# A change to a kernel

A Trainium2 kernel in raw Bass. Each change is traced through the code before it is run; then its result is given, and at the end why.

## The inputs

From the reference program:

~~~python
kernel_name = 'mk_gnn_preln_d2_gnn_r32_8e1ee1'
~~~

The reference program's inputs, by name, type and shape:

~~~text
x: float32 [256, 512]
src: int32 [4096]
dst: int32 [4096]
edge_attr_20: float32 [4096, 20]
edge_attr_4: float32 [4096, 4]
edge_weight: float32 [4096]
L0_gnn_weight: float32 [512, 512]
L0_gnn_bias: float32 [512]
L1_gnn_w_in2f_s: float32 [128, 32]
L1_gnn_w_in2f_v: float32 [128, 32]
L1_gnn_W1: float32 [20, 32]
L1_gnn_b1: float32 [32]
L1_gnn_W2: float32 [32, 192]
L1_gnn_b2: float32 [192]
L1_gnn_w_f2o1_s: float32 [64, 128]
L1_gnn_w_f2o1_v: float32 [64, 128]
L1_gnn_w_f2o2_s: float32 [128, 128]
L1_gnn_w_f2o2_v: float32 [128, 128]
~~~

## The kernel

This version passes the check below. Parts that the changes do not touch are left out, as marked.

~~~python
from contextlib import ExitStack
import math
import concourse.bass as bass
from concourse import mybir
P = 128
F32 = mybir.dt.float32
F32R = mybir.dt.float32r
BF16 = mybir.dt.bfloat16
I32 = mybir.dt.int32
ALU = mybir.AluOpType
ACT = mybir.ActivationFunctionType
NODES = 256
FEAT = 512
EDGES = 4096
B = FEAT // 4
F = 32
RADIAL = 20
NCH = NODES // P
KCH = FEAT // P
GROUPS = 4
CHUNKS = EDGES // (GROUPS * P)
TILES = GROUPS * CHUNKS
GLEN = EDGES // GROUPS
LN_EPS = 1e-5
H_SCALE = 1.0 / math.sqrt(B) / math.sqrt(2 * F)
IS3 = 1.0 / math.sqrt(3.0)
OUT_SCALE = 1.0 / math.sqrt(B)
# ... lines 28 to 34 stand in the diff
        def sem(name):
            return ctx.enter_context(nc.semaphore(name))
        bank = [ctx.enter_context(nc.psum_tensor(f"bank{i}", [P, 512], F32)) for i in range(8)]
        count_ps = [bank[0][:, 0:NODES], bank[1][:, 0:NODES]]
        h0t_ps = [bank[2][:], bank[3][:]]
        y_ps = [bank[4][:], bank[5][:]]
        z_ps = [bank[6][:], bank[7][:]]
        adj_ps = [bank[2][:, 0:NODES], bank[3][:, 0:NODES]]
        conv_ps = [bank[0][:], bank[1][:]]
        h1t_ps = [bank[2][:], bank[3][:]]
        h_ps = bank[4][:, 0:NCH * P]
        fil_ps = [bank[6][:], bank[7][:]]
        gath_ps = [bank[2][:], bank[3][:]]
        agg_ps = [bank[0][:, 0:NODES], bank[1][:, 0:NODES]]
# ... lines 49 to 54 stand in the diff
        ident = ident_wide[:, P:2 * P]
# ... lines 56 to 72 stand in the diff
        DT = sb("DT", [P, NCH, EDGES], BF16)
        stats = sb("stats", [P, NCH, 6])
# ... lines 75 to 95 stand in the diff
        z_abs = sb("z_abs", [P, GLEN])
# ... lines 97 to 117 stand in the diff
        t_abs, t_exp, t_ln, t_pos = (z_pos[:, i * NODES:(i + 1) * NODES] for i in range(4))
        os1 = sb("os1", [P, NODES])
# ... lines 120 to 145 stand in the diff
        block = ctx.enter_context(nc.Block())
        @block.sync
# ... lines 148 to 169 stand in the diff
                           allow_small_or_imprecise_dtypes=True).then_inc(iota_ready, 1)
            nc.gpsimd.memset(ident_wide[:], 0.0).then_inc(ident0, 1)
            pool.wait_ge(ident0, 1)
            nc.gpsimd.affine_select(out=ident_wide[:], in_=ident_wide[:], compare_op=ALU.not_equal, fill=1.0,
                                    base=P, pattern=[[-1, 3 * P]], channel_multiplier=1).then_inc(ident_ready, 1)
            nc.gpsimd.iota(node_id[:], [[P, NCH]], base=0, channel_multiplier=1,
                           allow_small_or_imprecise_dtypes=True).then_inc(iota_ready, 1)
            pool.wait_ge(ident_ready, 1)
# ... lines 178 to 199 stand in the diff
                nc.gpsimd.tensor_tensor(hid[:, cols], z_abs[:, cols], z_pos[:, cols], ALU.add).then_inc(hid_ready, 1)
            pool.wait_ge(in_bias, 16)
            pool.wait_ge(in_x, 16)
            pool.wait_ge(stats_done, NCH)
# ... lines 204 to 211 stand in the diff
            act.wait_ge(negmean_ready, 1)
            for c in range(NCH):
# ... lines 214 to 220 stand in the diff
            for n in range(2):
                cols = slice(512 * n, 512 * n + 512)
                act.wait_ge(z_done, n + 1)
                nc.scalar.activation(z_abs[:, cols], z_ps[n], ACT.Abs, bias=b1).then_inc(z_abs_ready, 1)
                nc.scalar.activation(z_pos[:, cols], z_ps[n], ACT.Relu, bias=b1).then_inc(z_free, 1)
                act.wait_ge(z_abs_ready, n + 1)
                nc.scalar.activation(z_abs[:, cols], z_abs[:, cols], ACT.Exp, scale=-1.0).then_inc(z_exp_ready, 1)
# ... lines 228 to 255 stand in the diff
                nc.scalar.copy(M_hi[:, k % 2], M[:, k % 2]).then_inc(mhi_ready, 1)
            act.wait_ge(scat_done, CHUNKS)
            nc.scalar.copy(agg_sb[:, 0], agg_ps[0]).then_inc(agg_ready, 1)
            act.wait_ge(os1_done, 1)
            nc.scalar.activation(t_abs, os1_ps, ACT.Abs).then_inc(t_abs_ready, 1)
            act.wait_ge(t_abs_ready, 1)
            nc.scalar.activation(t_exp, t_abs, ACT.Exp, scale=-1.0).then_inc(t_exp_ready, 1)
            act.wait_ge(t_exp_ready, 1)
            nc.scalar.activation(t_ln, t_exp, ACT.Ln, bias=half[:], scale=0.5).then_inc(t_ln_ready, 1)
        @block.vector
# ... lines 266 to 272 stand in the diff
            dve.wait_ge(stats_done, NCH)
            for c in range(NCH):
# ... lines 275 to 289 stand in the diff
            dve.wait_ge(adjsum_done, 1)
            dve.wait_ge(ident_ready, 1)
            for c in range(NCH):
                nc.vector.scalar_tensor_tensor(out=adj[:, c], in0=adj_ps[c], scalar=1.0,
                                               in1=ident_wide[:, P - P * c:3 * P - P * c], op0=ALU.min, op1=ALU.add,
                                               accum_out=degs[:, c:c + 1]).then_inc(adj_ready, 1)
# ... lines 296 to 344 stand in the diff
            dve.wait_ge(h_done, 2)
            for c in range(NCH):
                nc.vector.tensor_scalar(H[:, c], h_ps[:, c * P:(c + 1) * P], rstd1[:, c:c + 1], H_SCALE, ALU.mult,
                                        ALU.mult).then_inc(H_ready, 1)
# ... lines 349 to 351 left out
            nc.vector.tensor_tensor(H_rest[:], H[:], H_part[:, 0], ALU.subtract).then_inc(H_rest_ready, 1)
            dve.wait_ge(H_rest_ready, 1)
# ... lines 354 to 374 stand in the diff
                gath = gath_ps[b].rearrange("p (t c f) -> p t c f", t=GROUPS, c=4)
                dve.wait_ge(gath_done, k + 1)
                dve.wait_ge(qw_ready, 2 * k + 2)
                if k >= 2:
                    dve.wait_ge(mlo_ready, k - 1)
                nc.vector.tensor_tensor(dot3, gath[:, :, 1:4], QW[:, ts, 1:4, F:2 * F], ALU.mult).then_inc(dot_step, 1)
                nc.vector.tensor_tensor(M[:, b, :, 0:8:2], gath[:, :, 0:1].to_broadcast([P, GROUPS, 4, F]),
                                        QW[:, ts, :, 0:F], ALU.mult).then_inc(m_ready, 1)
                nc.vector.tensor_tensor(M[:, b, :, 3:8:2], gath[:, :, 1:4],
                                        QW[:, ts, 0:1, F:2 * F].to_broadcast([P, GROUPS, 3, F]),
                                        ALU.mult).then_inc(m_ready, 1)
                dve.wait_ge(dot_step, 2 * k + 1)
                nc.vector.tensor_tensor(dot2, dot3[:, :, 0], dot3[:, :, 1], ALU.add).then_inc(dot_step, 1)
                dve.wait_ge(dot_step, 2 * k + 2)
                nc.vector.tensor_tensor(M[:, b, :, 1], dot2, dot3[:, :, 2], ALU.add).then_inc(m_ready, 1)
            def low_parts(k):
                b = k % 2
                dve.wait_ge(mhi_ready, k + 1)
                if k >= 2:
                    dve.wait_ge(scat_done, k - 1)
# ... lines 395 to 401 stand in the diff
            dve.wait_ge(scat_done, CHUNKS)
            nc.vector.tensor_copy(agg_sb[:, 1], agg_ps[1]).then_inc(agg_ready, 1)
            dve.wait_ge(t_abs_ready, 1)
            nc.vector.tensor_scalar(t_pos, os1_ps, 0.0, None, ALU.max).then_inc(t_pos_ready, 1)
            dve.wait_ge(t_pos_ready, 1)
            dve.wait_ge(t_ln_ready, 1)
            nc.vector.tensor_tensor(os1[:], t_ln, t_pos, ALU.add).then_inc(os1_ready, 1)
            for c in range(NCH):
# ... lines 410 to 448 stand in the diff
                nc.tensor.matmul(adj_ps[c], ident_b[:], count_b[:, c], start=True, stop=False)
                for j in range(NCH):
                    last = nc.tensor.matmul(adj_ps[c][:, j * P:(j + 1) * P], count_b[:, j, c * P:(c + 1) * P],
# ... lines 452 to 477 stand in the diff
                pe.wait_ge(h1_ready, c + 1)
                for n in range(4):
# ... lines 480 to 487 stand in the diff
                                            h1t[:, c, n * P:(n + 1) * P], w, start=True, stop=True)
                last.then_inc(h_done, 1)
            def gather(k):
                if k == 0:
                    pe.wait_ge(H_part_ready, 3)
                    pe.wait_ge(dt_ready, 2)
                if k == CHUNKS // 2:
                    pe.wait_ge(dt_ready, 2 * NCH)
                if k >= 2:
                    pe.wait_ge(m_ready, 3 * (k - 1))
                for g in range(GROUPS):
                    t = k * GROUPS + g
                    for n in range(3 * NCH):
                        c, part = n % NCH, n // NCH
                        last = nc.tensor.matmul(gath_ps[k % 2][:, g * P:(g + 1) * P], DT[:, c, t * P:(t + 1) * P],
                                                H_part[:, part, c], start=n == 0, stop=n == 3 * NCH - 1)
                last.then_inc(gath_done, 1)
            def scatter(k):
                pe.wait_ge(mhi_ready, k + 1)
                pe.wait_ge(sr_ready, k + 1)
                for part in (M_hi, M_lo):
                    if part is M_lo:
                        pe.wait_ge(mlo_ready, k + 1)
                    for g in range(GROUPS):
                        t = k * GROUPS + g
                        for half_ in range(2):
                            rows = part[:, k % 2, g, 4 * half_:4 * half_ + 4].rearrange("p m f -> p (m f)")
                            last = nc.tensor.matmul(agg_ps[half_], rows, S_r[:, t],
                                                    start=t == 0 and part is M_hi,
# ... lines 517 to 529 stand in the diff
            pe.wait_ge(o2s_ready, 1)
            for c in range(NCH):
# ... lines 532 to 543 stand in the diff
        a = np.asarray(a)
        a = a.reshape((GROUPS, CHUNKS, P) + a.shape[1:])
        a = np.moveaxis(a, (2, 1, 0), (0, 1, 2))
        return np.ascontiguousarray(a.reshape((P, TILES) + a.shape[3:]))
    src, dst = np.asarray(i["src"]), np.asarray(i["dst"])
    w1 = np.asarray(i["L1_gnn_W1"])
    w1_diag = np.zeros((GROUPS * RADIAL, P), w1.dtype)
    for g in range(GROUPS):
# ... lines 552 to 557 stand in the diff
    pack[:, W_IN_V:W_IN_V + F] = i["L1_gnn_w_in2f_v"]
    pack[:, W_O1VT:W_O1VT + P] = np.tile(np.asarray(i["L1_gnn_w_f2o1_v"]).T, (1, 2))
    pack[:, W_O2V:W_O2V + P] = i["L1_gnn_w_f2o2_v"]
    pack[:, W_O2S:W_O2S + P] = i["L1_gnn_w_f2o2_s"]
    pack[0:2 * F, W_O1S:W_O1S + P] = i["L1_gnn_w_f2o1_s"]
    pack[:, W_B1] = np.tile(np.asarray(i["L1_gnn_b1"]), GROUPS)
    return {
        "x": np.asarray(i["x"]),
        "idx": np.concatenate([tiles(src), tiles(dst)], axis=1),
        "dst_row": dst.reshape(GROUPS, CHUNKS, P).transpose(1, 0, 2).reshape(1, EDGES),
# ... lines 568 to 574 stand in the diff
        "gcn_b": np.asarray(i["L0_gnn_bias"]).reshape(1, FEAT),
    }
def kernel(**inputs):
    import numpy as np
# ... lines 579 to 591 left out
~~~

## The check

Each version is built for the chip and then run in the instruction-level simulator with its race detector on. The run must end, and the outputs must be finite and agree with the reference within bounds. A version can fail by a data race, a semaphore race, a deadlock, NaN or inf, wrong values, a read of memory that it has not written, or a refusal by the build. The simulator fills memory that was never written with NaN and refuses most reads of bytes that still belong to an earlier tile. The race detector takes semaphore waits and drains, with what follows from them, as order. Queue order serves between TensorE's matmuls and transposes, except in the row-tile case below; on another engine it does not order a compute instruction's write after an earlier compute instruction's read, whatever the distance. It also counts as data races, when nothing orders them, two engines on one PSUM bank and 32-partition quadrant, reads included; two matmuls from different row tiles of one tiling mode into one bank and quadrant; and two Pool instructions in which different Q7 cores both read or both write the same 16 partitions, the cores being counted from each operand's start partition. A wait on an engine's compute instruction covers its earlier compute instructions. Most reads of SBUF or PSUM bytes last written under another tensor's name are refused, padding included.

## Change 1, to the kernel above

~~~diff
--- before.py
+++ after.py
@@ -28,7 +28,7 @@
 W_IN_S, W_IN_V, W_O1VT, W_O2V, W_O2S, W_O1S, W_B1 = 0, 32, 64, 192, 320, 448, 576
 W_PACK = 577
 FIL_ORDER = (0, 3, 2, 1)
-def gnn_kernel(nc, x, idx, dst_row, edge_cols, radial, w1_diag, w2_rep, b2_row, w_pack, gcn_w, gcn_b, out):
+def gnn_kernel(nc, x, idx, dst_row, edge_cols, radial, w1_diag, w2_diag, b2_row, w_pack, gcn_w, gcn_b, out):
     with ExitStack() as ctx:
         def sb(name, shape, dt=F32):
             return ctx.enter_context(nc.sbuf_tensor(name, shape, dt))
@@ -49,6 +49,7 @@
         wvv_ps = bank[5][:, 0:P]
         os1_ps = bank[4][:, 0:NODES]
         fin_ps = [bank[6][:], bank[7][:]]
+        os2_ps = bank[5][:, 0:NODES]
         iota_b = sb("iota_b", [P, NODES], BF16)
         node_id = sb("node_id", [P, NCH])
         ident_wide = sb("ident_wide", [P, 3 * P])
@@ -56,17 +57,15 @@
         ident_b = sb("ident_b", [P, P], BF16)
         ones3 = sb("ones3", [3, P], BF16)
         idx_i = sb("idx_i", [P, 2 * TILES], I32)
-        idx_f = sb("idx_f", [P, 2 * TILES])
-        dst_low = sb("dst_low", [P, EDGES // 2], I32)
+        idx_b = sb("idx_b", [P, 2 * TILES, 2], BF16)
         edge_sb = sb("edge_sb", [P, 5 * TILES])
         w1_sb = sb("w1_sb", [GROUPS * RADIAL, P])
-        w2_sb = sb("w2_sb", [P, 4 * F])
         b2_sb = sb("b2_sb", [3, 4 * F])
         wp = sb("wp", [P, W_PACK])
-        gw = sb("gw", [P, KCH, FEAT])
+        gw_hi = sb("gw_hi", [P, KCH, FEAT], F32R)
+        gw_lo = sb("gw_lo", [P, KCH, FEAT], F32R)
         bias_sb = sb("bias_sb", [P, FEAT])
         x_sb = sb("x_sb", [P, NCH, FEAT])
-        dst_high = gw[:].rearrange("p k n -> p (k n)").bitcast(I32)
         S = sb("S", [P, TILES, NODES], BF16)
         D = sb("D", [P, TILES, NODES], BF16)
         S_r = sb("S_r", [P, TILES, NODES], F32R)
@@ -75,21 +74,25 @@
         mv = sb("mv", [P, NCH, 2])
         negmean = sb("negmean", [P, NCH])
         h0 = sb("h0", [P, NCH, FEAT])
-        h0t = sb("h0t", [P, NCH, FEAT])
+        h0t_hi = sb("h0t_hi", [P, NCH, FEAT], F32R)
+        h0t_lo = sb("h0t_lo", [P, NCH, FEAT], F32R)
         count_b = sb("count_b", [P, NCH, NODES], BF16)
-        adj = sb("adj", [P, NCH, NODES])
+        adj = sb("adj", [P, NCH, NODES], F32R)
         degs = sb("degs", [P, 2 * NCH])
         roots = sb("roots", [P, 2 * NCH])
         rsq = sb("rsq", [P, 2 * NCH])
-        y_s = sb("y_s", [P, NCH, FEAT])
+        y_hi = sb("y_hi", [P, NCH, FEAT], F32R)
+        y_lo = sb("y_lo", [P, NCH, FEAT], F32R)
         x1 = sb("x1", [P, NCH, FEAT])
         stats1 = sb("stats1", [P, NCH, 6])
         mv1 = sb("mv1", [P, NCH, 2])
-        negmean1 = sb("negmean1", [P, NCH])
+        sum1 = sb("sum1", [P, NCH])
+        mean1 = sb("mean1", [P, NCH])
         var1 = sb("var1", [P, NCH])
         std1 = sb("std1", [P, NCH])
         rstd1 = sb("rstd1", [P, NCH])
-        h1, h1t = h0, h0t
+        h1 = h0
+        h1t = sb("h1t", [P, NCH, FEAT])
         H = sb("H", [P, NCH, P])
         H_rest = sb("H_rest", [P, NCH, P])
         H_part = sb("H_part", [P, 3, NCH, P], BF16)
@@ -97,21 +100,26 @@
         radial_sb = z_abs[0:GROUPS * RADIAL]
         z_pos = sb("z_pos", [P, GLEN])
         hid = sb("hid", [P, GLEN])
-        w2_diag = sb("w2_diag", [P, GROUPS * 4 * F])
-        b2_s = sb("b2_s", [3, 4 * F])
-        b2_rest = sb("b2_rest", [3, 2, 4 * F])
+        w2_sb = sb("w2_sb", [P, GROUPS * 4 * F])
+        b2_rest = sb("b2_rest", [3, 4 * F])
         b2_part = sb("b2_part", [3, 3, 4 * F], BF16)
-        b2_acc = sb("b2_acc", [3, 2, 4 * F])
+        b2_row_part = sb("b2_row_part", [3, 3, 4 * F], BF16)
+        b2_sum = sb("b2_sum", [3, 4 * F])
         b2_sel = sb("b2_sel", [3, GROUPS, 4 * F], BF16)
         q = sb("q", [P, TILES, 4])
         QW = sb("QW", [P, TILES, 4, 2 * F])
+        fil_sb = sb("fil_sb", [P, 2, 512])
+        early = QW[:].rearrange("p t c f -> p (t c f)")
+        gw = early[:, 0:2048].rearrange("p (k n) -> p k n", k=KCH)
+        dst_b = early[:, 2048:4096].bitcast(BF16)
+        dst_all = early[:, 4096:8192].bitcast(I32)
         free = D[:].rearrange("p t n -> p (t n)").bitcast(F32)
         M = free[:, 0:2048].rearrange("p (b t m f) -> p b t m f", b=2, t=GROUPS, m=8)
         dot3 = free[:, 2048:2432].rearrange("p (t c f) -> p t c f", t=GROUPS, c=3)
         dot2 = free[:, 2432:2560].rearrange("p (t f) -> p t f", t=GROUPS)
         out_sb = free[:, 2560:3584].rearrange("p (c f) -> p c f", c=NCH)
-        M_hi = sb("M_hi", [P, 2, GROUPS, 8, F], F32R)
-        M_lo = sb("M_lo", [P, 2, GROUPS, 8, F], F32R)
+        M_hi, M_lo = (part[:].rearrange("p k n -> p (k n)").rearrange("p (b t m f) -> p b t m f", b=2, t=GROUPS, m=8)
+                      for part in (gw_hi, gw_lo))
         wvv = sb("wvv", [P, 3, P])
         o2s = sb("o2s", [P, P])
         agg_sb = sb("agg_sb", [P, 2, NODES])
@@ -120,26 +128,26 @@
         half = sb("half", [P, 1])
         half_ready = sem("half_ready")
         in_idx, in_x, in_edge, in_radial, in_w1 = map(sem, ("in_idx", "in_x", "in_edge", "in_radial", "in_w1"))
-        in_gw, in_pack, in_w2, in_b2, in_bias, in_dst = map(sem, ("in_gw", "in_pack", "in_w2", "in_b2", "in_bias", "in_dst"))
-        out_done, in_dst_high = sem("out_done"), sem("in_dst_high")
+        in_gw, in_gw2, in_pack, in_w2, in_b2, in_bias, in_dst = map(sem, ("in_gw", "in_gw2", "in_pack", "in_w2", "in_b2", "in_bias", "in_dst"))
+        out_done = sem("out_done")
         iota_ready, ident0, ident_ready, identb_ready = map(sem, ("iota_ready", "ident0", "ident_ready", "identb_ready"))
-        idxf_ready, onehots_ready, dt_ready, sr_ready = map(sem, ("idxf_ready", "onehots_ready", "dt_ready", "sr_ready"))
+        idxb_ready, onehots_ready, dt_ready, sr_ready = map(sem, ("idxb_ready", "onehots_ready", "dt_ready", "sr_ready"))
         stats_done, mv_done, negmean_ready, h0_ready = map(sem, ("stats_done", "mv_done", "negmean_ready", "h0_ready"))
-        h0t_done, h0t_ready, y_done, counts_done = map(sem, ("h0t_done", "h0t_ready", "y_done", "counts_done"))
+        h0t_done, h0t_ready, h0t_lo_ready, gw_hi_ready, gw_lo_ready, y_done, counts_done = map(sem, ("h0t_done", "h0t_ready", "h0t_lo_ready", "gw_hi_ready", "gw_lo_ready", "y_done", "counts_done"))
         count_ready, adjsum_done, adj_ready, degs_ready = map(sem, ("count_ready", "adjsum_done", "adj_ready", "degs_ready"))
-        roots_ready, rsq_ready, ys_ready, conv_done = map(sem, ("roots_ready", "rsq_ready", "ys_ready", "conv_done"))
+        roots_ready, rsq_ready, yhi_ready, ylo_ready, conv_done = map(sem, ("roots_ready", "rsq_ready", "yhi_ready", "ylo_ready", "conv_done"))
         xb_ready, x1_ready, stats1_done, mv1_done = map(sem, ("xb_ready", "x1_ready", "stats1_done", "mv1_done"))
         negmean1_ready, var1_ready, std1_ready, rstd1_ready = map(sem, ("negmean1_ready", "var1_ready", "std1_ready", "rstd1_ready"))
         h1_ready, h1t_done, h1t_ready, h_done = map(sem, ("h1_ready", "h1t_done", "h1t_ready", "h_done"))
         H_ready, H_rest_ready, H_part_ready = map(sem, ("H_ready", "H_rest_ready", "H_part_ready"))
         z_done, z_abs_ready, z_exp_ready, z_ln_ready, z_free = map(sem, ("z_done", "z_abs_ready", "z_exp_ready", "z_ln_ready", "z_free"))
-        hid_ready, w2_zeroed, w2_ready, b2_step, b2_ready = map(sem, ("hid_ready", "w2_zeroed", "w2_ready", "b2_step", "b2_ready"))
+        hid_ready, b2_step, b2_ready, dstb_ready, filsb_ready, sum1_ready, o1s_ready = map(sem, ("hid_ready", "b2_step", "b2_ready", "dstb_ready", "filsb_ready", "sum1_ready", "o1s_ready"))
         q_ready, fil_done, qw_ready = map(sem, ("q_ready", "fil_done", "qw_ready"))
         gath_done, gath_used, dot_step, m_ready, mhi_ready, mlo_ready, scat_done = map(
             sem, ("gath_done", "gath_used", "dot_step", "m_ready", "mhi_ready", "mlo_ready", "scat_done"))
         wvv_zeroed, wvv_done, wvv_ready, o2s_ready, agg_ready, os1_done = map(sem, ("wvv_zeroed", "wvv_done", "wvv_ready", "o2s_ready", "agg_ready", "os1_done"))
-        t_abs_ready, t_exp_ready, t_ln_ready, t_pos_ready, os1_ready, fin_done, out_ready = map(
-            sem, ("t_abs_ready", "t_exp_ready", "t_ln_ready", "t_pos_ready", "os1_ready", "fin_done", "out_ready"))
+        t_abs_ready, t_exp_ready, t_ln_ready, t_pos_ready, os1_ready, fin_done, os2_done, out_ready = map(
+            sem, ("t_abs_ready", "t_exp_ready", "t_ln_ready", "t_pos_ready", "os1_ready", "fin_done", "os2_done", "out_ready"))
         x_v = x.rearrange("(c p) f -> p c f", p=P)
         out_v = out.rearrange("(c p) f -> p c f", p=P)
         gw_v = gcn_w.rearrange("(k p) n -> p k n", p=P)
@@ -148,22 +156,22 @@
         def _(sp):
             sp.dma_start(idx_i[:], idx).then_inc(in_idx, 16)
             sp.dma_start(x_sb[:], x_v).then_inc(in_x, 16)
-            sp.dma_start(gw[:, 0:2], gw_v[:, 0:2]).then_inc(in_gw, 16)
-            sp.dma_start(gw[:, 2:4], gw_v[:, 2:4]).then_inc(in_gw, 16)
             sp.dma_start(w1_sb[:], w1_diag).then_inc(in_w1, 16)
             sp.dma_start(radial_sb, radial).then_inc(in_radial, 16)
+            sp.dma_start(gw[:, 0:2], gw_v[:, 0:2]).then_inc(in_gw, 16)
+            sp.dma_start(gw[:, 2:4], gw_v[:, 2:4]).then_inc(in_gw2, 16)
             sp.dma_start(wp[:], w_pack).then_inc(in_pack, 16)
             sp.dma_start(edge_sb[:], edge_cols).then_inc(in_edge, 16)
-            sp.dma_start(w2_sb[:], w2_rep).then_inc(in_w2, 16)
             sp.dma_start(b2_sb[:], b2_row.to_broadcast([3, 4 * F])).then_inc(in_b2, 16)
+            sp.dma_start(dst_all, dst_row.to_broadcast([P, EDGES])).then_inc(in_dst, 16)
+            sp.dma_start(w2_sb[:], w2_diag).then_inc(in_w2, 16)
             sp.dma_start(bias_sb[:], gcn_b.to_broadcast([P, FEAT])).then_inc(in_bias, 16)
-            sp.dma_start(dst_low[:], dst_row[:, 0:EDGES // 2].to_broadcast([P, EDGES // 2])).then_inc(in_dst, 16)
-            sp.wait_ge(y_done, NCH)
-            sp.dma_start(dst_high, dst_row[:, EDGES // 2:EDGES].to_broadcast([P, EDGES // 2])).then_inc(in_dst_high, 16)
             for c in range(NCH):
                 sp.wait_ge(out_ready, c + 1)
-                sp.dma_start(out_v[:, c], out_sb[:, c]).then_inc(out_done, 16)
-            sp.wait_ge(out_done, 16 * NCH)
+                sp.dma_start(out_v[:, c, B:FEAT], out_sb[:, c, B:FEAT]).then_inc(out_done, 16)
+            sp.wait_ge(out_ready, NCH + 1)
+            sp.dma_start(out_v[:, :, 0:B], out_sb[:, :, 0:B]).then_inc(out_done, 16)
+            sp.wait_ge(out_done, 16 * (NCH + 1))
         @block.gpsimd
         def _(pool):
             nc.gpsimd.iota(iota_b[:], [[1, NODES]], base=0, channel_multiplier=0,
@@ -178,22 +186,10 @@
             nc.gpsimd.tensor_copy(ident_b[:], ident).then_inc(identb_ready, 1)
             nc.gpsimd.memset(ones3[:], 1.0).then_inc(b2_ready, 1)
             nc.gpsimd.memset(wvv[:], 0.0).then_inc(wvv_zeroed, 1)
-            nc.gpsimd.memset(w2_diag[:], 0.0).then_inc(w2_zeroed, 1)
-            pool.wait_ge(w2_zeroed, 1)
-            pool.wait_ge(in_w2, 16)
-            for g in range(GROUPS):
-                rows = slice(F * g, F * g + F)
-                col = g * 4 * F
-                if g >= 1:
-                    pool.wait_ge(w2_ready, 2 * g)
-                nc.gpsimd.tensor_copy(w2_diag[rows, col:col + 3 * F], w2_sb[rows, 0:3 * F]).then_inc(w2_ready, 1)
-                nc.gpsimd.tensor_scalar(w2_diag[rows, col + 3 * F:col + 4 * F], w2_sb[rows, 3 * F:4 * F], IS3, None,
-                                        ALU.mult).then_inc(w2_ready, 1)
-            pool.wait_ge(w2_ready, 2 * GROUPS)
-            pool.wait_ge(in_edge, 16)
-            nc.gpsimd.tensor_tensor(q[:], edge_sb[:, 0:4 * TILES].rearrange("p (t c) -> p t c", c=4),
-                                    edge_sb[:, 4 * TILES:5 * TILES, None].to_broadcast([P, TILES, 4]),
-                                    ALU.mult).then_inc(q_ready, 1)
+            for n, ready in enumerate((in_gw, in_gw2)):
+                pool.wait_ge(gw_hi_ready, n + 1)
+                nc.gpsimd.tensor_tensor(gw_lo[:, 2 * n:2 * n + 2], gw[:, 2 * n:2 * n + 2],
+                                        gw_hi[:, 2 * n:2 * n + 2].bitcast(F32), ALU.subtract).then_inc(gw_lo_ready, 1)
             for n in range(2):
                 cols = slice(512 * n, 512 * n + 512)
                 pool.wait_ge(z_ln_ready, n + 1)
@@ -204,8 +200,48 @@
             pool.wait_ge(h0_ready, NCH)
             nc.gpsimd.tensor_tensor(x_sb[:], x_sb[:], bias_sb[:, None, :].to_broadcast([P, NCH, FEAT]),
                                     ALU.add).then_inc(xb_ready, 1)
+            pool.wait_ge(in_edge, 16)
+            nc.gpsimd.tensor_tensor(q[:], edge_sb[:, 0:4 * TILES].rearrange("p (t c) -> p t c", c=4),
+                                    edge_sb[:, 4 * TILES:5 * TILES, None].to_broadcast([P, TILES, 4]),
+                                    ALU.mult).then_inc(q_ready, 1)
+            pool.wait_ge(in_b2, 16)
+            pool.wait_ge(q_ready, 1)
+            nc.gpsimd.tensor_copy(b2_part[:, 0], b2_sb[:]).then_inc(b2_step, 1)
+            pool.wait_ge(b2_step, 1)
+            nc.gpsimd.tensor_tensor(b2_rest[:], b2_sb[:], b2_part[:, 0], ALU.subtract).then_inc(b2_step, 1)
+            pool.wait_ge(b2_step, 2)
+            nc.gpsimd.tensor_copy(b2_part[:, 1], b2_rest[:]).then_inc(b2_step, 1)
+            pool.wait_ge(b2_step, 3)
+            nc.gpsimd.tensor_tensor(b2_part[:, 2], b2_rest[:], b2_part[:, 1], ALU.subtract).then_inc(b2_step, 1)
+            pool.wait_ge(b2_step, 4)
+            nc.gpsimd.tensor_tensor(b2_row_part[:], b2_part[:],
+                                    ident_wide[0:3, P:P + 3, None].to_broadcast([3, 3, 4 * F]),
+                                    ALU.mult).then_inc(b2_step, 1)
+            pool.wait_ge(b2_step, 5)
+            nc.gpsimd.tensor_tensor(b2_sum[:], b2_row_part[:, 0], b2_row_part[:, 1], ALU.add).then_inc(b2_step, 1)
+            pool.wait_ge(b2_step, 6)
+            nc.gpsimd.tensor_tensor(b2_sel[:], b2_sum[:, None, :].to_broadcast([3, GROUPS, 4 * F]),
+                                    b2_row_part[:, 2:3].to_broadcast([3, GROUPS, 4 * F]), ALU.add).then_inc(b2_ready, 1)
             pool.wait_ge(in_pack, 16)
+            pool.wait_ge(b2_ready, 2)
             nc.gpsimd.tensor_scalar(o2s[:], wp[:, W_O2S:W_O2S + P], OUT_SCALE, None, ALU.mult).then_inc(o2s_ready, 1)
+            pool.wait_ge(o2s_ready, 1)
+            nc.gpsimd.tensor_scalar(wp[F:2 * F, W_O1S:W_O1S + P], wp[F:2 * F, W_O1S:W_O1S + P], IS3, None,
+                                    ALU.mult).then_inc(o1s_ready, 1)
+            pool.wait_ge(o1s_ready, 1)
+            pool.wait_ge(q_ready, 1)
+            pool.wait_ge(gw_lo_ready, 2)
+            for k in range(CHUNKS):
+                ts = slice(k * GROUPS, (k + 1) * GROUPS)
+                fil = fil_sb[:, k % 2].rearrange("p (t h f) -> p t h f", t=GROUPS, h=2)
+                pool.wait_ge(filsb_ready, k + 1)
+                if k == 2:
+                    pool.wait_ge(dt_ready, NCH)
+                nc.gpsimd.tensor_tensor(QW[:, ts, 0], fil[:, :, 0], q[:, ts, 0:1].to_broadcast([P, GROUPS, 2 * F]),
+                                        ALU.mult).then_inc(qw_ready, 1)
+                nc.gpsimd.tensor_tensor(QW[:, ts, 1:4], fil[:, :, 1:2].to_broadcast([P, GROUPS, 3, 2 * F]),
+                                        q[:, ts, 1:4, None].to_broadcast([P, GROUPS, 3, 2 * F]),
+                                        ALU.mult).then_inc(qw_ready, 1)
         @block.scalar
         def _(act):
             nc.scalar.preload_act_table_set("natural_log_exp_and_others")
@@ -214,7 +250,10 @@
                 nc.scalar.activation(h0[:, c], x_sb[:, c], ACT.Relu, bias=negmean[:, c:c + 1]).then_inc(h0_ready, 1)
             for c in range(NCH):
                 act.wait_ge(h0t_done, c + 1)
-                nc.scalar.copy(h0t[:, c], h0t_ps[c]).then_inc(h0t_ready, 1)
+                nc.scalar.copy(h0t_hi[:, c], h0t_ps[c]).then_inc(h0t_ready, 1)
+            for n, ready in enumerate((in_gw, in_gw2)):
+                act.wait_ge(ready, 16)
+                nc.scalar.copy(gw_hi[:, 2 * n:2 * n + 2], gw[:, 2 * n:2 * n + 2]).then_inc(gw_hi_ready, 1)
             act.wait_ge(in_pack, 16)
             act.wait_ge(half_ready, 1)
             b1 = wp[:, W_B1:W_B1 + 1]
@@ -228,28 +267,39 @@
                 act.wait_ge(z_exp_ready, n + 1)
                 nc.scalar.activation(z_abs[:, cols], z_abs[:, cols], ACT.Ln, bias=half[:], scale=0.5).then_inc(z_ln_ready, 1)
             nc.scalar.preload_act_table_set("sqrt_and_others")
-            for k in range(5):
+            act.wait_ge(in_dst, 16)
+            for n in range(2):
+                cols = slice(2048 * n, 2048 * n + 2048)
+                nc.scalar.copy(dst_b[:, cols], dst_all[:, cols]).then_inc(dstb_ready, 1)
+            act.wait_ge(degs_ready, 2)
+            nc.scalar.activation(roots[:], degs[:], ACT.Sqrt).then_inc(roots_ready, 1)
+            def scatter_onehots(k):
                 act.wait_ge(onehots_ready, k + 1)
                 nc.scalar.copy(S_r[:, k * GROUPS:(k + 1) * GROUPS], S[:, k * GROUPS:(k + 1) * GROUPS]).then_inc(sr_ready, 1)
-            act.wait_ge(degs_ready, 2)
-            nc.scalar.activation(roots[:], degs[:], ACT.Sqrt).then_inc(roots_ready, 1)
-            act.wait_ge(y_done, 2)
-            act.wait_ge(rsq_ready, 1)
-            nc.scalar.activation(y_s[:, 1], y_ps[1], ACT.Copy, scale=rsq[:, 3:4]).then_inc(ys_ready, 1)
+            def filters_out(k):
+                act.wait_ge(fil_done, k + 1)
+                if k >= 2:
+                    act.wait_ge(qw_ready, 2 * k - 2)
+                nc.scalar.copy(fil_sb[:, k % 2], fil_ps[k % 2]).then_inc(filsb_ready, 1)
+            for k in range(4):
+                scatter_onehots(k)
+            filters_out(0)
+            filters_out(1)
+            act.wait_ge(h1t_done, 1)
+            nc.scalar.copy(h1t[:, 0], h1t_ps[0]).then_inc(h1t_ready, 1)
             act.wait_ge(var1_ready, 1)
             nc.scalar.activation(std1[:], var1[:], ACT.Sqrt).then_inc(std1_ready, 1)
             nc.scalar.preload_act_table_set("natural_log_exp_and_others")
-            act.wait_ge(h1t_done, 1)
-            nc.scalar.copy(h1t[:, 0], h1t_ps[0]).then_inc(h1t_ready, 1)
-            for k in range(5, CHUNKS):
-                act.wait_ge(onehots_ready, k + 1)
-                nc.scalar.copy(S_r[:, k * GROUPS:(k + 1) * GROUPS], S[:, k * GROUPS:(k + 1) * GROUPS]).then_inc(sr_ready, 1)
+            act.wait_ge(wvv_zeroed, 1)
             act.wait_ge(wvv_done, 1)
-            act.wait_ge(wvv_zeroed, 1)
             nc.scalar.mul(wvv[2 * F:P, 0:3:2], wvv_ps[2 * F:P, None, :].to_broadcast([2 * F, 2, P]),
                           OUT_SCALE).then_inc(wvv_ready, 1)
             nc.scalar.mul(wvv[0:2 * F, 1], wvv_ps[0:2 * F], OUT_SCALE).then_inc(wvv_ready, 1)
             for k in range(CHUNKS):
+                if k + 2 < CHUNKS:
+                    filters_out(k + 2)
+                if k + 4 < CHUNKS:
+                    scatter_onehots(k + 4)
                 act.wait_ge(m_ready, 3 * k + 3)
                 if k >= 2:
                     act.wait_ge(scat_done, k - 1)
@@ -266,7 +316,19 @@
         def _(dve):
             nc.vector.memset(half[:], 0.5).then_inc(half_ready, 1)
             dve.wait_ge(in_idx, 16)
-            nc.vector.tensor_copy(idx_f[:], idx_i[:]).then_inc(idxf_ready, 1)
+            nc.vector.tensor_copy(idx_b[:], idx_i[:, :, None].to_broadcast([P, 2 * TILES, 2])).then_inc(idxb_ready, 1)
+            dve.wait_ge(idxb_ready, 1)
+            dve.wait_ge(iota_ready, 1)
+            def onehots(k):
+                for side, hot in enumerate((S, D)):
+                    first = side * TILES + k * GROUPS
+                    last = nc.vector.tensor_tensor(
+                        hot[:, k * GROUPS:(k + 1) * GROUPS].rearrange("p t (n two) -> p t n two", two=2),
+                        idx_b[:, first:first + GROUPS, None, :].to_broadcast([P, GROUPS, NODES // 2, 2]),
+                        iota_b[:, None, :].to_broadcast([P, GROUPS, NODES]).rearrange("p t (n two) -> p t n two", two=2),
+                        ALU.is_equal)
+                last.then_inc(onehots_ready, 1)
+            onehots(0)
             dve.wait_ge(in_x, 16)
             for c in range(NCH):
                 nc.vector.bn_stats(stats[:, c], x_sb[:, c]).then_inc(stats_done, 1)
@@ -275,15 +337,14 @@
                 nc.vector.bn_aggr(mv[:, c], stats[:, c]).then_inc(mv_done, 1)
             dve.wait_ge(mv_done, NCH)
             nc.vector.tensor_scalar(negmean[:], mv[:, :, 0], -1.0, None, ALU.mult).then_inc(negmean_ready, 1)
-            dve.wait_ge(idxf_ready, 1)
-            dve.wait_ge(iota_ready, 2)
-            for k in range(CHUNKS):
-                for g in range(GROUPS):
-                    t = k * GROUPS + g
-                    nc.vector.tensor_scalar(S[:, t], iota_b[:], idx_f[:, t:t + 1], None, ALU.is_equal)
-                    last = nc.vector.tensor_scalar(D[:, t], iota_b[:], idx_f[:, TILES + t:TILES + t + 1], None,
-                                                   ALU.is_equal)
-                last.then_inc(onehots_ready, 1)
+            for k in range(1, 5):
+                onehots(k)
+            for c in range(NCH):
+                dve.wait_ge(h0t_ready, c + 1)
+                nc.vector.tensor_tensor(h0t_lo[:, c], h0t_ps[c], h0t_hi[:, c].bitcast(F32),
+                                        ALU.subtract).then_inc(h0t_lo_ready, 1)
+            for k in range(5, CHUNKS):
+                onehots(k)
             dve.wait_ge(counts_done, 1)
             for c in range(NCH):
                 nc.vector.tensor_scalar(count_b[:, c], count_ps[c], 1.0, None, ALU.min).then_inc(count_ready, 1)
@@ -296,49 +357,44 @@
             dve.wait_ge(adj_ready, NCH)
             nc.vector.scalar_tensor_tensor(out=degs[:, NCH:2 * NCH], in0=mv[:, :, 1], scalar=LN_EPS,
                                            in1=degs[:, 0:NCH], op0=ALU.add, op1=ALU.mult).then_inc(degs_ready, 2)
+            dve.wait_ge(dstb_ready, 2)
+            dve.wait_ge(iota_ready, 2)
+            nc.vector.tensor_scalar(DT[:, 0], dst_b, node_id[:, 0:1], None, ALU.is_equal).then_inc(dt_ready, 1)
             dve.wait_ge(roots_ready, 1)
             nc.vector.reciprocal(rsq[:], roots[:]).then_inc(rsq_ready, 1)
             dve.wait_ge(rsq_ready, 1)
-            dve.wait_ge(y_done, 1)
-            nc.vector.tensor_scalar(y_s[:, 0], y_ps[0], rsq[:, 2:3], None, ALU.mult).then_inc(ys_ready, 1)
-            dve.wait_ge(in_b2, 16)
-            nc.vector.tensor_copy(b2_s[:, 0:3 * F], b2_sb[:, 0:3 * F]).then_inc(b2_step, 1)
-            nc.vector.tensor_scalar(b2_s[:, 3 * F:4 * F], b2_sb[:, 3 * F:4 * F], IS3, None, ALU.mult).then_inc(b2_step, 1)
-            dve.wait_ge(b2_step, 2)
-            nc.vector.tensor_copy(b2_part[:, 0], b2_s[:]).then_inc(b2_step, 1)
-            dve.wait_ge(b2_step, 3)
-            nc.vector.tensor_tensor(b2_rest[:, 0], b2_s[:], b2_part[:, 0], ALU.subtract).then_inc(b2_step, 1)
-            nc.vector.tensor_scalar(b2_acc[:, 0], b2_part[:, 0], ident_wide[0:3, P:P + 1], None, ALU.mult).then_inc(b2_step, 1)
-            dve.wait_ge(b2_step, 5)
-            nc.vector.tensor_copy(b2_part[:, 1], b2_rest[:, 0]).then_inc(b2_step, 1)
-            dve.wait_ge(b2_step, 6)
-            nc.vector.tensor_tensor(b2_part[:, 2], b2_rest[:, 0], b2_part[:, 1], ALU.subtract).then_inc(b2_step, 1)
-            nc.vector.scalar_tensor_tensor(out=b2_acc[:, 1], in0=b2_part[:, 1], scalar=ident_wide[0:3, P + 1:P + 2],
-                                           in1=b2_acc[:, 0], op0=ALU.mult, op1=ALU.add).then_inc(b2_step, 1)
-            dve.wait_ge(b2_step, 8)
-            nc.vector.scalar_tensor_tensor(out=b2_rest[:, 1], in0=b2_part[:, 2], scalar=ident_wide[0:3, P + 2:P + 3],
-                                           in1=b2_acc[:, 1], op0=ALU.mult, op1=ALU.add).then_inc(b2_step, 1)
-            dve.wait_ge(b2_step, 9)
-            nc.vector.tensor_copy(b2_sel[:], b2_rest[:, 1:2].to_broadcast([3, GROUPS, 4 * F])).then_inc(b2_ready, 1)
-            dve.wait_ge(in_dst, 16)
-            for c in range(NCH):
-                nc.vector.tensor_scalar(DT[:, c, 0:EDGES // 2], dst_low[:], node_id[:, c:c + 1], None,
-                                        ALU.is_equal).then_inc(dt_ready, 1)
+            for c in range(NCH):
+                if c == 1:
+                    nc.vector.tensor_scalar(DT[:, 1], dst_b, node_id[:, 1:2], None, ALU.is_equal).then_inc(dt_ready, 1)
+                dve.wait_ge(y_done, c + 1)
+                scale = rsq[:, NCH + c:NCH + c + 1]
+                nc.vector.tensor_scalar(y_hi[:, c], y_ps[c], scale, None, ALU.mult).then_inc(yhi_ready, 1)
+                dve.wait_ge(yhi_ready, c + 1)
+                nc.vector.scalar_tensor_tensor(out=y_lo[:, c], in0=y_ps[c], scalar=scale,
+                                               in1=y_hi[:, c].bitcast(F32), op0=ALU.mult,
+                                               op1=ALU.subtract).then_inc(ylo_ready, 1)
             dve.wait_ge(xb_ready, 1)
             for c in range(NCH):
                 dve.wait_ge(conv_done, c + 1)
                 nc.vector.scalar_tensor_tensor(out=x1[:, c], in0=conv_ps[c], scalar=rsq[:, c:c + 1], in1=x_sb[:, c],
-                                               op0=ALU.mult, op1=ALU.add).then_inc(x1_ready, 1)
+                                               op0=ALU.mult, op1=ALU.add,
+                                               accum_out=sum1[:, c:c + 1]).then_inc(x1_ready, 1)
                 dve.wait_ge(x1_ready, c + 1)
+                nc.vector.tensor_scalar(mean1[:, c:c + 1], sum1[:, c:c + 1], 1.0 / FEAT, None,
+                                        ALU.mult).then_inc(sum1_ready, 1)
+                dve.wait_ge(sum1_ready, c + 1)
+                nc.vector.tensor_scalar(h1[:, c], x1[:, c], mean1[:, c:c + 1], 0.0, ALU.subtract,
+                                        ALU.max).then_inc(h1_ready, 1)
+            for c in range(NCH):
+                if c == 1:
+                    dve.wait_ge(h1t_done, 2)
+                    nc.vector.tensor_copy(h1t[:, 1], h1t_ps[1]).then_inc(h1t_ready, 1)
                 nc.vector.bn_stats(stats1[:, c], x1[:, c]).then_inc(stats1_done, 1)
-                dve.wait_ge(stats1_done, c + 1)
+            dve.wait_ge(stats1_done, NCH)
+            for c in range(NCH):
                 nc.vector.bn_aggr(mv1[:, c], stats1[:, c]).then_inc(mv1_done, 1)
-                dve.wait_ge(mv1_done, c + 1)
-                nc.vector.tensor_scalar(h1[:, c], x1[:, c], mv1[:, c, 0:1], 0.0, ALU.subtract,
-                                        ALU.max).then_inc(h1_ready, 1)
+            dve.wait_ge(mv1_done, NCH)
             nc.vector.tensor_scalar(var1[:], mv1[:, :, 1], LN_EPS, None, ALU.add).then_inc(var1_ready, 1)
-            dve.wait_ge(h1t_done, 2)
-            nc.vector.tensor_copy(h1t[:, 1], h1t_ps[1]).then_inc(h1t_ready, 1)
             dve.wait_ge(std1_ready, 1)
             nc.vector.reciprocal(rstd1[:], std1[:]).then_inc(rstd1_ready, 1)
             dve.wait_ge(rstd1_ready, 1)
@@ -354,21 +410,6 @@
             nc.vector.tensor_copy(H_part[:, 1], H_rest[:]).then_inc(H_part_ready, 1)
             dve.wait_ge(H_part_ready, 2)
             nc.vector.tensor_tensor(H_part[:, 2], H_rest[:], H_part[:, 1], ALU.subtract).then_inc(H_part_ready, 1)
-            dve.wait_ge(in_dst_high, 16)
-            for c in range(NCH):
-                nc.vector.tensor_scalar(DT[:, c, EDGES // 2:EDGES], dst_high, node_id[:, c:c + 1], None,
-                                        ALU.is_equal).then_inc(dt_ready, 1)
-            def filters(k):
-                ts = slice(k * GROUPS, (k + 1) * GROUPS)
-                fil = fil_ps[k % 2].rearrange("p (t h f) -> p t h f", t=GROUPS, h=2)
-                dve.wait_ge(fil_done, k + 1)
-                if k == 0:
-                    dve.wait_ge(q_ready, 1)
-                nc.vector.tensor_tensor(QW[:, ts, 0], fil[:, :, 0], q[:, ts, 0:1].to_broadcast([P, GROUPS, 2 * F]),
-                                        ALU.mult).then_inc(qw_ready, 1)
-                nc.vector.tensor_tensor(QW[:, ts, 1:4], fil[:, :, 1:2].to_broadcast([P, GROUPS, 3, 2 * F]),
-                                        q[:, ts, 1:4, None].to_broadcast([P, GROUPS, 3, 2 * F]),
-                                        ALU.mult).then_inc(qw_ready, 1)
             def messages(k):
                 ts = slice(k * GROUPS, (k + 1) * GROUPS)
                 b = k % 2
@@ -395,7 +436,6 @@
                 nc.vector.tensor_tensor(M_lo[:, b], M[:, b], M_hi[:, b].bitcast(F32), ALU.subtract).then_inc(mlo_ready, 1)
             for k in range(CHUNKS + 1):
                 if k < CHUNKS:
-                    filters(k)
                     messages(k)
                 if k >= 1:
                     low_parts(k - 1)
@@ -410,39 +450,51 @@
                 dve.wait_ge(fin_done, c + 1)
                 nc.vector.tensor_tensor(out_sb[:, c, B:FEAT].rearrange("p (d c) -> p d c", c=3),
                                         fin_ps[c][:, B:FEAT].rearrange("p (c d) -> p d c", c=3),
-                                        x1[:, c, B:FEAT].rearrange("p (d c) -> p d c", c=3), ALU.add)
-                nc.vector.tensor_tensor(out_sb[:, c, 0:B], fin_ps[c][:, 0:B], x1[:, c, 0:B],
+                                        x1[:, c, B:FEAT].rearrange("p (d c) -> p d c", c=3),
                                         ALU.add).then_inc(out_ready, 1)
+            dve.wait_ge(os2_done, 1)
+            nc.vector.tensor_tensor(out_sb[:, :, 0:B], os2_ps.rearrange("p (c d) -> p c d", c=NCH), x1[:, :, 0:B],
+                                    ALU.add).then_inc(out_ready, 1)
         @block.tensor
         def _(pe):
-            pe.wait_ge(ident_ready, 1)
-            for c in range(NCH):
-                pe.wait_ge(h0_ready, c + 1)
-                for k in range(KCH):
-                    last = nc.tensor.transpose(h0t_ps[c][:, k * P:(k + 1) * P], h0[:, c, k * P:(k + 1) * P], ident)
-                last.then_inc(h0t_done, 1)
-            pe.wait_ge(in_w1, 16)
-            pe.wait_ge(in_radial, 16)
-            for n in range(2):
-                nc.tensor.matmul(z_ps[n], w1_sb[:], radial_sb[:, 512 * n:512 * n + 512], start=True,
-                                 stop=True).then_inc(z_done, 1)
-            for k in range(CHUNKS):
+            def count(k):
                 pe.wait_ge(onehots_ready, k + 1)
                 for g in range(GROUPS):
                     t = k * GROUPS + g
                     for c in range(NCH):
                         last = nc.tensor.matmul(count_ps[c], S[:, t, c * P:(c + 1) * P], D[:, t],
                                                 start=t == 0, stop=t == TILES - 1)
-            last.then_inc(counts_done, 1)
+                if k == CHUNKS - 1:
+                    last.then_inc(counts_done, 1)
+            count(0)
+            pe.wait_ge(in_w1, 16)
+            pe.wait_ge(in_radial, 16)
+            for n in range(2):
+                nc.tensor.matmul(z_ps[n], w1_sb[:], radial_sb[:, 512 * n:512 * n + 512], start=True,
+                                 stop=True).then_inc(z_done, 1)
+            pe.wait_ge(ident_ready, 1)
+            for c in range(NCH):
+                pe.wait_ge(h0_ready, c + 1)
+                for k in range(KCH):
+                    last = nc.tensor.transpose(h0t_ps[c][:, k * P:(k + 1) * P], h0[:, c, k * P:(k + 1) * P], ident)
+                last.then_inc(h0t_done, 1)
+            for k in range(1, CHUNKS):
+                count(k)
             def convolve_weights(c):
                 pe.wait_ge(h0t_ready, c + 1)
-                for k in range(KCH):
-                    last = nc.tensor.matmul(y_ps[c], h0t[:, c, k * P:(k + 1) * P], gw[:, k], start=k == 0,
-                                            stop=k == KCH - 1)
+                n = 0
+                for a, b in ((h0t_hi, gw_hi), (h0t_lo, gw_hi), (h0t_hi, gw_lo)):
+                    if a is h0t_hi:
+                        pe.wait_ge(gw_hi_ready if b is gw_hi else gw_lo_ready, 2)
+                    else:
+                        pe.wait_ge(h0t_lo_ready, c + 1)
+                    for k in range(KCH):
+                        last = nc.tensor.matmul(y_ps[c], a[:, c, k * P:(k + 1) * P], b[:, k], start=n == 0,
+                                                stop=n == 3 * KCH - 1)
+                        n += 1
                 last.then_inc(y_done, 1)
-            pe.wait_ge(in_gw, 32)
             convolve_weights(0)
-            pe.wait_ge(h0t_ready, 2)
+            pe.wait_ge(h0t_lo_ready, 2)
             pe.wait_ge(count_ready, 2)
             pe.wait_ge(identb_ready, 1)
             for c in range(NCH):
@@ -452,26 +504,31 @@
                                             ident_b[:], start=False, stop=j == NCH - 1)
             last.then_inc(adjsum_done, 1)
             convolve_weights(1)
-            pe.wait_ge(ys_ready, 2)
-            for c in range(NCH):
-                for j in range(NCH):
-                    last = nc.tensor.matmul(conv_ps[c], adj[:, j, c * P:(c + 1) * P], y_s[:, j], start=j == 0,
-                                            stop=j == NCH - 1)
-                last.then_inc(conv_done, 1)
+            n = 0
+            for j in range(NCH):
+                for part in (y_hi, y_lo):
+                    pe.wait_ge(yhi_ready if part is y_hi else ylo_ready, j + 1)
+                    for c in range(NCH):
+                        last = nc.tensor.matmul(conv_ps[c], adj[:, j, c * P:(c + 1) * P], part[:, j], start=n == 0,
+                                                stop=n == 2 * NCH - 1)
+                        if n == 2 * NCH - 1:
+                            last.then_inc(conv_done, 1)
+                    n += 1
             def filter_out(k):
                 pe.wait_ge(hid_ready, k // 4 + 1)
                 if k == 0:
                     pe.wait_ge(z_free, 2)
-                    pe.wait_ge(w2_ready, 2 * GROUPS)
+                    pe.wait_ge(in_w2, 16)
                     pe.wait_ge(b2_ready, 2)
                 if k >= 2:
-                    pe.wait_ge(qw_ready, 2 * k - 2)
-                nc.tensor.matmul(fil_ps[k % 2], hid[:, k * P:(k + 1) * P], w2_diag[:], start=True, stop=False)
+                    pe.wait_ge(filsb_ready, k - 1)
+                nc.tensor.matmul(fil_ps[k % 2], hid[:, k * P:(k + 1) * P], w2_sb[:], start=True, stop=False)
                 nc.tensor.matmul(fil_ps[k % 2], ones3[:], b2_sel[:].rearrange("p g f -> p (g f)"), start=False,
                                  stop=True).then_inc(fil_done, 1)
             filter_out(0)
             filter_out(1)
             pe.wait_ge(in_pack, 16)
+            pe.wait_ge(ylo_ready, 2)
             nc.tensor.matmul(wvv_ps, wp[:, W_O1VT:W_O1VT + P], wp[:, W_O2V:W_O2V + P], start=True,
                              stop=True).then_inc(wvv_done, 1)
             for c in range(NCH):
@@ -480,8 +537,9 @@
                     part = h1[:, c, 0:B] if n == 0 else h1[:, c, B + n - 1:FEAT:3]
                     last = nc.tensor.transpose(h1t_ps[c][:, n * P:(n + 1) * P], part, ident)
                 last.then_inc(h1t_done, 1)
-            for c in range(NCH):
-                pe.wait_ge(h1t_ready, 2)
+            pe.wait_ge(ylo_ready, 2)
+            for c in range(NCH):
+                pe.wait_ge(h1t_ready, c + 1)
                 for n in range(4):
                     w = wp[:, W_IN_S:W_IN_S + F] if n == 0 else wp[:, W_IN_V:W_IN_V + F]
                     last = nc.tensor.matmul(h_ps[:, c * P + n * F:c * P + (n + 1) * F],
@@ -517,13 +575,15 @@
                                                     stop=t == TILES - 1 and part is M_lo)
                 last.then_inc(scat_done, 1)
             gather(0)
+            gather(1)
             for k in range(CHUNKS):
                 if k + 2 < CHUNKS:
                     filter_out(k + 2)
-                if k + 1 < CHUNKS:
-                    gather(k + 1)
                 scatter(k)
+                if k + 2 < CHUNKS:
+                    gather(k + 2)
             pe.wait_ge(agg_ready, 2)
+            pe.wait_ge(o1s_ready, 1)
             nc.tensor.matmul(os1_ps, wp[:, W_O1S:W_O1S + P], agg_sb[:, 0], start=True,
                              stop=True).then_inc(os1_done, 1)
             pe.wait_ge(wvv_ready, 2)
@@ -532,12 +592,14 @@
                 nodes = slice(c * P, (c + 1) * P)
                 nc.tensor.matmul(fin_ps[c][:, B:2 * B], agg_sb[:, 0, nodes], wvv[:, 0], start=True, stop=True)
                 nc.tensor.matmul(fin_ps[c][:, 2 * B:4 * B], agg_sb[:, 1, nodes],
-                                 wvv[:, 1:3].rearrange("p d n -> p (d n)"), start=True, stop=True)
+                                 wvv[:, 1:3].rearrange("p d n -> p (d n)"), start=True,
+                                 stop=True).then_inc(fin_done, 1)
             pe.wait_ge(os1_ready, 1)
             for c in range(NCH):
-                nc.tensor.matmul(fin_ps[c][:, 0:B], os1[:, c * P:(c + 1) * P], o2s[:], start=True,
-                                 stop=True).then_inc(fin_done, 1)
-_INS = ["x", "idx", "dst_row", "edge_cols", "radial", "w1_diag", "w2_rep", "b2_row", "w_pack", "gcn_w", "gcn_b"]
+                last = nc.tensor.matmul(os2_ps[:, c * P:(c + 1) * P], os1[:, c * P:(c + 1) * P], o2s[:], start=True,
+                                        stop=True)
+            last.then_inc(os2_done, 1)
+_INS = ["x", "idx", "dst_row", "edge_cols", "radial", "w1_diag", "w2_diag", "b2_row", "w_pack", "gcn_w", "gcn_b"]
 def lay_out(i):
     import numpy as np
     def tiles(a):
@@ -552,6 +614,9 @@
         w1_diag[g * RADIAL:(g + 1) * RADIAL, g * F:(g + 1) * F] = w1
     w2 = np.asarray(i["L1_gnn_W2"]).reshape(F, F, 6)[:, :, list(FIL_ORDER)]
     w2 = w2.transpose(0, 2, 1).reshape(F, 4 * F)
+    w2_diag = np.zeros((P, GROUPS * 4 * F), w2.dtype)
+    for g in range(GROUPS):
+        w2_diag[g * F:(g + 1) * F, g * 4 * F:(g + 1) * 4 * F] = w2
     b2 = np.asarray(i["L1_gnn_b2"]).reshape(F, 6)[:, list(FIL_ORDER)].T.reshape(1, 4 * F)
     pack = np.zeros((P, W_PACK), w1.dtype)
     pack[:, W_IN_S:W_IN_S + F] = i["L1_gnn_w_in2f_s"]
@@ -568,7 +633,7 @@
         "edge_cols": np.concatenate([tiles(i["edge_attr_4"]).reshape(P, 4 * TILES), tiles(i["edge_weight"])], axis=1),
         "radial": np.asarray(i["edge_attr_20"]).reshape(GROUPS, GLEN, RADIAL).transpose(0, 2, 1).reshape(-1, GLEN),
         "w1_diag": w1_diag,
-        "w2_rep": np.tile(w2, (GROUPS, 1)),
+        "w2_diag": w2_diag,
         "b2_row": b2,
         "w_pack": pack,
         "gcn_w": np.asarray(i["L0_gnn_weight"]),
~~~

### Trace

1. Inventory, in diff order.
- Header: `w2_rep` becomes `w2_diag`.
- `os2_ps` is added on bank 5.
- `idx_b` (bf16 pairs) replaces `idx_f`. `gw_hi`/`gw_lo` are F32R. `dst_low` and `dst_high` go.
- `h0t`, `y` split into hi/lo; `adj` is F32R; `sum1`, `mean1` and a separate `h1t` appear.
- `fil_sb` is added; `gw`, `dst_b`, `dst_all` overlay `QW`; `M_hi`/`M_lo` overlay `gw_hi`/`gw_lo`.
- Semaphores are renamed and added.
- SP: DMA order, one `dst_all` load, three output stores.
- Pool: w2 build removed; gw_lo, b2 chain, o1s scale and QW products added.
- ACT: hi copies, `dst_b`, `filters_out`, reordered one-hots.
- DVE: paired one-hots, lo parts, DT made in two full-width instructions, LN sums, `filters` removed, final adds.
- PE: count/transposes reordered, three-term products, `h1t_ready` wait per chunk, two gathers ahead, os2.
- Host: `w2_diag`.

2. The QW overlay. QW holds 32 × 4 × 64 = 8192 fp32 per partition, 1024 per chunk of four tiles. `gw` is 0:2048 (chunks 0, 1), `dst_b` 2048:4096 (chunks 2, 3), `dst_all` 4096:8192 (chunks 4 to 7). Can Pool overwrite something still being read? Before k=0 it does `pool.wait_ge(gw_lo_ready, 2)`, and each gw_lo instruction waited for `gw_hi_ready`, so ACT's gw reads are over. At k=2 it does `pool.wait_ge(dt_ready, NCH)`: both DVE reads of `dst_b` are done, and they came after `dstb_ready` 2, which ends the reads of `dst_all`. All views carry the name QW. No overlap remains.

3. M_hi over gw_hi. First M_hi write is behind `act.wait_ge(m_ready, 3)`, which rests on QW, gathers and H, hence on PE after both `convolve_weights`. The Pool read of gw_hi precedes its QW work. M_lo waits `mhi_ready`, so it is later still. The bytes are safe.

4. Banks 2 and 3. ACT copies `h0t_ps[c]`, DVE subtracts after `h0t_ready` c+1, so the two readers of one bank are ordered. `adj_ps` writes wait `pe.wait_ge(h0t_lo_ready, 2)`. That closes the bank conflict.

5. Banks 4 to 7. y_lo reads end before `pe.wait_ge(ylo_ready, 2)`, which precedes wvv_ps in bank 5 and h_ps in bank 4. os2_ps follows `pe.wait_ge(wvv_ready, 2)`. fil_ps[k % 2] is rewritten after `filsb_ready` k-1: for k=2 that is 1, the copy of chunk 0. fin_ps follows `agg_ready`, which needs scat_done 8, hence mhi_ready 8, which ACT reaches after all filter copies. DVE's read of fin_ps[0] meets PE only in banks 7 and 5.

6. fil_sb slots. ACT at k=2 waits `qw_ready` 2 (chunk 0's two products), at k=7 waits 12, chunk 5's. Pool waits `filsb_ready` k+1. In the ACT loop, `filters_out(2)` needs PE's filter_out(2), issued at the start of PE's loop behind `filsb_ready` 1. No cycle here.

7. h1t. ACT does `nc.scalar.copy(h1t[:, 0], h1t_ps[0]).then_inc(h1t_ready, 1)`, DVE does the same for chunk 1, and PE now does `pe.wait_ge(h1t_ready, c + 1)` where the old code waited 2. At c=0 the value 1 could come from either engine. Is DVE's copy ordered after ACT's? DVE waits `h1t_done` 2, ACT `h1t_done` 1; ACT may still be in `scatter_onehots` or `filters_out(1)`. Nothing orders them, so PE can read h1t[:, 0] before it is written. By the printed order this is a real semaphore hazard. The DVE copy comes after chunk 1's transposes and `bn_stats` of chunk 0, so ACT usually leads.

8. DT and its waits. The removed blocks incremented `dt_ready` 2 × NCH = 4 times: low halves for two c, high halves for two c. The new lines are `nc.vector.tensor_scalar(DT[:, 0], dst_b, ...).then_inc(dt_ready, 1)` and the same for `DT[:, 1]`, so the final value is 2. The waits on it:
- Pool at k=2: NCH = 2, met.
- PE in gather(0): `pe.wait_ge(dt_ready, 2)`, met.
- PE in gather: `if k == CHUNKS // 2: pe.wait_ge(dt_ready, 2 * NCH)`.
Does the last one survive the change? The hunks around it run from old 480 to 487 and from old 517; the offset is 58 on both sides of the gap, so gather is unaltered. CHUNKS = 4096 / 512 = 8, so k = 4 waits for 4.

9. Could another increment raise it? No other printed line touches `dt_ready`. The left-out lines 349 to 351 lie between H and H_rest, and the added diff lines contain only the two. The one `.then_inc` per instruction adds 1 each.

10. Run PE's tail by hand. gather(0), gather(1). k=0: filter_out(2), scatter(0), gather(2) behind `m_ready` 3. k=1: filter_out(3), scatter(1), gather(3). k=2: filter_out(4), scatter(2), then gather(4) stops on dt_ready ≥ 4 with value 2. DVE finishes messages(3) and stops in messages(4) on `gath_done` 5; ACT stops on `m_ready` 15; SP stays on `out_ready` 1. Nobody is left to raise dt_ready.

11. Other places, briefly. One-hots: `idx_b` pairs against iota views have matching shapes [P, 4, 128, 2]; `iota_ready` 1 covers iota_b. conv_done is raised once per c on its fourth matmul. out_done reaches 48, as waited. The b2 chain steps 1 to 6 match its waits. The o1s scale on wp partitions 32 to 63 is guarded by `pe.wait_ge(o1s_ready, 1)`, and the other wp readers use other columns.

12. Weighing. Two faults stand. The `h1t_ready` wait of 1, which either ACT or DVE can meet, is earlier in the program but depends on the schedule or on how the detector judges it. The wait of 4 on a semaphore that only reaches 2 blocks gather(4) on every schedule, and the output stores are never reached. The forecast is a hang, with a semaphore race as the second possibility.

Verdict before the run: it deadlocks (chance of passing: 2 in 100).

### Result

The version failed with a semaphore race.

~~~text
SemaphoreRace: PE (I-634) waits for semaphore $152 h1t_ready >= 1, which can be met by Activation (I-196) (incremented it to 1) and also by DVE (I-334) (incremented it to 2): on hardware the wait may pass after either.
~~~

## Trying a fix

Step 7 found it: $152 h1t_ready >= 1 accepts Activation I-196 or DVE I-334; DVE's copy must follow ACT's. Step 8's gather wait for 4 must go too. Moving filters to Pool also unordered dot3 reuse: messages(1) must wait for messages(0), m_ready 3.

~~~diff
--- before.py
+++ after.py
@@ -389,4 +389,5 @@
                 if c == 1:
                     dve.wait_ge(h1t_done, 2)
+                    dve.wait_ge(h1t_ready, 1)
                     nc.vector.tensor_copy(h1t[:, 1], h1t_ps[1]).then_inc(h1t_ready, 1)
                 nc.vector.bn_stats(stats1[:, c], x1[:, c]).then_inc(stats1_done, 1)
@@ -417,4 +418,6 @@
                 dve.wait_ge(gath_done, k + 1)
                 dve.wait_ge(qw_ready, 2 * k + 2)
+                if k >= 1:
+                    dve.wait_ge(m_ready, 3 * k)
                 if k >= 2:
                     dve.wait_ge(mlo_ready, k - 1)
@@ -550,6 +553,4 @@
                     pe.wait_ge(H_part_ready, 3)
                     pe.wait_ge(dt_ready, 2)
-                if k == CHUNKS // 2:
-                    pe.wait_ge(dt_ready, 2 * NCH)
                 if k >= 2:
                     pe.wait_ge(m_ready, 3 * (k - 1))
~~~

DVE's increment now follows ACT's, and ACT makes its copy before it waits for var1_ready, so no cycle arises. gather(0) already waits for both full-width DT writes. The m_ready wait orders the last read of dot3 and dot2 before their rewrite, and counts only earlier DVE work. The main risk is another lost ordering or a wrong value that the early race hid; the walked counts make a pass likely. Chance of passing: 82 in 100.

The patched version passed the check.

The pass shows all three edits together suffice; none was tested alone, nor was the patched version run on a chip. The `h1t_ready` fault is cured with more order than needed: "DVE's copy must follow ACT's" holds only while one semaphore serves both chunks. One per chunk would keep the copies free to overlap and spare `bn_stats` of chunk 1 that wait. The `m_ready` wait adds order only at k=1; later `mlo_ready` covers it.

## Why change 1 failed

The deciding rule is the message's: a wait at a partial count that different engines' increments can meet. The earlier kernel had the same two incrementers, but `pe.wait_ge(h1t_ready, 2)` needed both. A chip can be harmed: the Trainium skill's architecture page says engines synchronize only through semaphores, so PE may read `h1t[:, 0]` unwritten.

Two further faults, neither seen in a message, rest on the code. A wait for more than a semaphore ever reaches never ends. And by the check's rule, queue order on DVE does not place a write after an earlier read: `nc.vector.tensor_tensor(M[:, b, :, 1], dot2, dot3[:, :, 2], ALU.add)` of chunk 0 is followed by chunk 1's write of `dot3`. Before, DVE's own `filters(1)` lay between them, and `dve.wait_ge(qw_ready, 2 * k + 2)` waited for it, which covered DVE's earlier instructions. The change made that count Pool's.

The trace in hindsight. Step 7 found the reported fault. The error is in step 12, which put the certain hang above it because the race "depends on the schedule or on how the detector judges it". The check lists a semaphore race as a failure of its own, and the message applies it although the run took the good order. PE also reaches `pe.wait_ge(h1t_ready, c + 1)` long before gather(4). Ranking by what is met first would have given the semaphore race.

Steps 8 and 9 hold, and so does PE's stop in step 10. One detail of step 10 is false: ACT would not get as far as `m_ready` 15. It would stop at its k = 3, where `filters_out(5)` waits for `fil_done` 6, because PE issues filter_out(5) only after gather(4). The patched version deletes that `dt_ready` wait; the hang itself was not seen in a run.

No step visited the scratch tiles in `messages`, so step 12's "Two faults stand" counts one too few. Taking `filters(k)` out of DVE's loop also took away what its own `qw_ready` wait had ordered. For every semaphore whose incrementing engine changes, each remaining wait should be asked what else it used to cover.

To carry over. When a wait asks for less than the full count of a semaphore that several engines raise, check that each increment it does not count is ordered after the wait, or after the increments that it counts. Without that order the wait can be reported even if the run takes the good order, and before any hang further down the program.
